# A change to a kernel

A Trainium2 kernel in raw Bass. Each change is traced through the code before it is run; then its result is given, and at the end why.

## The kernel

This version passes the check below. Parts that the changes do not touch are left out, as marked.

~~~python
from contextlib import ExitStack
import concourse.bass as bass
from concourse import mybir
F32 = mybir.dt.float32
F16 = mybir.dt.float16
BF16 = mybir.dt.bfloat16
I16 = mybir.dt.int16
I32 = mybir.dt.int32
ALU = mybir.AluOpType
ACT = mybir.ActivationFunctionType
AXIS = mybir.AxisListType
P = 128
# ... lines 13 to 22 left out
    def wait_ge(self, sem, value):
        if value > self.seen.get(sem, 0):
            self.eng.wait_ge(sem, value)
            self.seen[sem] = value
# ... lines 27 to 45 left out
def decoder_kernel(nc, x, skip, ctx_in, w_qkv, w_proj, k_turned, w_gate, w_up, w_down,
                   gate_scale, up_scale, down_scale, x1_dram, wq8_dram, out):
    V, S, G, T, Y = nc.vector, nc.scalar, nc.gpsimd, nc.tensor, nc.sync
    B, N, C = x.shape
    HEADS, D = 16, C // 16
    CB = C // P
    NT = N // P
    M_HEADS, M_POS = k_turned.shape[0], N // k_turned.shape[0]
    INNER = w_gate.shape[1]
    IB = INNER // P
    SCORE_SCALE = float(D) ** -0.5
    PAIRS = HEADS // 2
    HALVES = 2
    H_HEADS = HEADS // HALVES
    HP = PAIRS // HALVES
# ... lines 61 to 64 left out
    PIECE = 768
    PIECES = 2 * CB * INNER // PIECE
    NX, NPACK, NP = 8, 3, 3
    HIGH_ON_ACT = (1, 2, 3, 4, 5, 6, 7)
    with ExitStack() as ctx:
# ... lines 70 to 83 left out
        wmax = sb(ctx, "wmax", [P, 2, PIECES // 2], F32)
# ... lines 85 to 122 left out
        fw_pow = [q(f"fw_pow{i}", [P, PIECE], F32) for i in range(2)]
# ... lines 124 to 126 left out
        blockmax = [q(f"blockmax{i}", [P, PAIRS, 6], F32) for i in range(2)]
# ... lines 128 to 160 left out
        planes = q("planes", [P, 2, L], I16)
        vT = q("vT", [P, LB, MT], F32)
        kv_skip = q("kv_skip", [P, LB * B, M_POS], F32)
        g_skip = q("g_skip", [P, LB * B], F32)
        c_skip = q("c_skip", [P, LB, MT], F32)
        kv_all = [q(f"kv{i}", [P, LB, B, M_POS, M_POS], F32) for i in range(2)]
        kv = [kv_all[i // LB][:, i % LB] for i in range(2 * LB)]
        kv_sum = q("kv_sum", [P, B, M_POS, M_POS], F32)
        kv12 = q("kv12", [P, B, M_POS, M_POS], F32)
        shared = [q(f"shared{i}", [P, HALF], F32) for i in range(6)]
        toep_own = q("toep_own", [P, 3, P], F32)
        z = q("z", [P, HB, M_POS, M_POS], F32)
        oT = [q(f"oT{i}", [P, LB, MT], F32) for i in range(2)]
        fn = [q(f"fn{i}", [P, C], F32) for i in range(2)]
        fnh = q("fnh", [P, GROUP, C], F16)
        fnl = q("fnl", [P, GROUP, C], F16)
        fT = q("fT", [P, CB, 2, GN], F16)
        sil = [q(f"sil{i}", [P, GN], F32) for i in range(2)]
        fu = [q(f"fu{i}", [P, GN], F32) for i in range(2)]
        fuH = q("fuH", [P, IB, GN], F16)
        fuL = [q(f"fuL{i}", [P, GN], F16) for i in range(IB - 4)]
        with ExitStack() as down_prep:
            d_raw = [sb(down_prep, f"d_raw{i}", [P, C], F32) for i in range(2)]
            d_pow = [sb(down_prep, f"d_pow{i}", [P, C], F32) for i in range(2)]
        fuL += [q(f"fuL{i}", [P, GN], F16) for i in range(IB - 4, IB)]
        yo = [q(f"yo{i}", [P, C], F32) for i in range(2)]
        x1_head = x1_dram.rearrange("(b h i) c -> h b i c", h=M_HEADS, i=M_POS)
        out_head = out.rearrange("b (h i) c -> h b i c", h=M_HEADS)
        ctx_head = ctx_in.rearrange("b (h i) c -> h b i c", h=M_HEADS)
        const_done = signal("const_done")
        C_IDENT, C_BASE, C_MASKS, C_PART1, C_ONCE = 2, 8, 13, 17, 22
        tables_in = signal("tables_in")
        x_in, x1_out, x1_last = signals("x_in", 4), signals("x1_out", NX), signals("x1_last", NT)
        wraw_in = signals("wraw_in", 4)
        vec_step, act_step, pool_step = signal("vec_step"), signal("act_step"), signal("pool_step")
        stats_done, var_done, shift_done, xn_done = signal("stats"), signal("var"), signal("shift"), signal("xn")
        xmax_done, c_done, inv_done = signal("xmax"), signal("c"), signal("inv")
        xround_done, diag_done = signal("xround"), signal("diag")
        cbc_pe, cbc_done, xqT_pe, xqT_done = signal("cbc_pe"), signal("cbc"), signal("xqT_pe"), signal("xqT")
        wsum_dve, wsum_act, wtot_pe, wscale_done = signal("wsum_dve"), signal("wsum_act"), signal("wtot_pe"), signal("wscale")
        tern_dve, tern_act, wtr_pe = signal("tern_dve"), signal("tern_act"), signal("wtr_pe")
        wT_act, wT_dve = signal("wT_act"), signal("wT_dve")
        tab_pe, tab_done = signal("tab_pe"), signal("tab")
        qk_pe, qk_scaled, qk_high, qk_low = signal("qk_pe"), signal("qk_scaled"), signal("qk_high"), signal("qk_low")
        first_low = signal("first_low")
        packed = signals("packed", NPACK)
        v_pe, v_high, v_low = signal("v_pe"), signal("v_high"), signal("v_low")
        s_pe, max_done = signal("s_pe"), signal("max")
        negmax_done, mT_pe, mT_high, mT_low = signal("negmax"), signal("mT_pe"), signal("mT_high"), signal("mT_low")
        st_pe, exp_done = signal("st_pe"), signal("exp")
        high_act, high_dve, low_done = signal("p_high_act"), signal("p_high_dve"), signal("p_low")
        pv_pe, pv_out = signal("pv_pe"), signal("pv_out")
        o_mult, omax_done, ostep_done, oscale_done = signal("o_mult"), signal("omax"), signal("ostep"), signal("oscale")
        o_sum, o_round, c2_done = signal("o_sum"), signal("o_round"), signal("c2")
        oqT_pe, oqT_done = signal("oqT_pe"), signal("oqT")
        proj_pe, x1_done = signal("proj_pe"), signal("x1")
        fw_in, fw_stored = signals("fw_in", 2), signal("fw_stored")
        fw_mask, fw_pow_done, fw_scaled, fw_added, fw_taken = (signal("fw_mask"), signal("fw_pow"), signal("fw_scaled"),
                                                               signal("fw_added"), signal("fw_taken"))
        m_xin, m_cin, m_tin = signals("m_xin", GROUP), signal("m_cin"), signal("m_tin")
        m_xrows = signals("m_xrows", 2)
        m_toep, m_var, m_rstd, m_shift, m_v = (signal("m_toep"), signal("m_var"), signal("m_rstd"),
                                               signal("m_shift"), signal("m_v"))
        m_split, m_turned, m_ojoin, m_xsum = signal("m_split"), signal("m_turned"), signal("m_ojoin"), signal("m_xsum")
        m_ctr, m_cT, m_vtr, m_vT = signal("m_ctr"), signal("m_cT"), signal("m_vtr"), signal("m_vT")
        m_kvk, m_g, m_ck, m_oc = signal("m_kvk"), signal("m_g"), signal("m_ck"), signal("m_oc")
        m_kv, m_kvp, m_kvs = signal("m_kv"), signal("m_kvp"), signal("m_kvs")
        m_own, m_sh, m_shc = signal("m_own"), signal("m_sh"), signal("m_shc")
        m_y, m_zm, m_z, m_o, m_x2 = signal("m_y"), signal("m_zm"), signal("m_z"), signal("m_o"), signal("m_x2")
        gate_up_in = signal("gate_up_in")
        d_in = signals("d_in", 2)
        d_pow_done, d_added, d_taken = signal("d_pow"), signal("d_added"), signal("d_taken")
        mx_done, mall_done, bound_done = signal("mx"), signal("mall"), signal("bound")
        f_var, f_rstd, f_shift, f_n, f_nh, f_nl = (signal("f_var"), signal("f_rstd"), signal("f_shift"),
                                                   signal("f_n"), signal("f_nh"), signal("f_nl"))
        f_turned = signal("f_turned")
        f_tr, f_T, f_gu, f_silu, f_fuse = signal("f_tr"), signal("f_T"), signal("f_gu"), signal("f_silu"), signal("f_fuse")
        f_fh, f_fl, f_down, f_y, f_out = signal("f_fh"), signal("f_fl"), signal("f_down"), signal("f_y"), signal("f_out")
        f_stored = signals("f_stored", 2)
        PROB = HP + 2
# ... lines 241 to 247 stand in the diff
        NEXT_TURN_AT, NEXT_COPY_AT, NEXT_OUT_AT = (5, 6), (6, 7), 7
        def out_count(b, t):
# ... lines 250 to 256 stand in the diff
        def pair(t, lag):
            n = t - lag
            return n if 0 <= n < B * PAIRS else None
        def batches(t, begin, steps, first=0):
            for b in range(first, B):
                k = t - begin - b * PAIRS
# ... lines 263 to 269 stand in the diff
            at = (FIRST_V_SPLIT_AT if split else FIRST_V_AT) if b == 0 else (V_SPLIT_AT if split else V_AT)
            return at.index(k) if k in at else None
        def halves(t):
            for use in range(max(0, t // HP - 2), t // HP + 1):
# ... lines 274 to 284 stand in the diff
            if p in HIGH_ON_ACT:
                return high_act, b * len(HIGH_ON_ACT) + HIGH_ON_ACT.index(p) + 1
            other = [i for i in range(PAIRS) if i not in HIGH_ON_ACT]
            return high_dve, b * len(other) + other.index(p) + 1
        W_ORDER = (1, 0, 2, 3)
        def wT_by_act(i, ob):
            return i == 0 or (i >= 2 and ob % 2 == 0)
        def wT_copies(i, ob, by_act):
            done = W_ORDER[:W_ORDER.index(i)]
            return (sum(wT_by_act(j, o) == by_act for j in done for o in range(WB))
                    + sum(wT_by_act(i, o) == by_act for o in range(ob + 1)))
        def w_turned(i, ob):
            return WB * W_ORDER.index(i) + ob + 1
        def low_made(n):
            on_dve = len(FIRST_LOW_ON_DVE)
            if n in FIRST_LOW_ON_DVE:
                return first_low, FIRST_LOW_ON_DVE.index(n) + 1
            return qk_low, n + 1 - (on_dve if n >= 4 else 0)
        def turning(t):
            for i, at in ((2, V_WEIGHTS_AT), (3, PROJ_WEIGHTS_AT)):
                if t in at:
                    yield i, range(2 * at.index(t), 2 * at.index(t) + 2)
        def wT_ready(w, i):
            w.wait_ge(wT_act, wT_copies(i, WB - 1, True))
            w.wait_ge(wT_dve, wT_copies(i, WB - 1, False))
        def qk_groups(s):
            return s % 2, 2 * (s // 2)
        def wait_packed(w, b):
            w.wait_ge(packed[b % NPACK], 16 * 4 * R * (b // NPACK + 1))
        def projected(w):
            w.wait_ge(xqT_pe, 2 * B)
            w.wait_ge(cbc_pe, B)
            w.wait_ge(qk_scaled, 4 * B)
            w.wait_ge(qk_high, 4 * B)
            w.wait_ge(*low_made(4 * B - 1))
            w.wait_ge(v_pe, 2 * B)
            for b in range(B - NPACK, B):
                wait_packed(w, b)
        def scored(w):
            projected(w)
            w.wait_ge(s_pe, B * PAIRS)
            w.wait_ge(st_pe, B * PAIRS)
        def x1_stored_but_two(w):
            for b in range(B - NX, B - 2):
                w.wait_ge(x1_out[b % NX], 16 * (b // NX + 1))
        def x1_stored(w, t):
            x1_stored_but_two(w)
            w.wait_ge(x1_last[t], 32)
        def part1_done(w):
            for t in range(NT):
                x1_stored(w, t)
            for h in range(2):
                w.wait_ge(m_xrows[h], 32)
            w.wait_ge(fw_stored, 16 * PIECES)
            w.wait_ge(fw_pow_done, PIECES)
            w.wait_ge(fw_taken, PIECES)
        HEAD_STEPS = 2 * LB
        GROUP_STEPS = GROUP * HEAD_STEPS
        NORM_STEPS, UNITS, UNIT_STEPS = 7, 2 * IB + 2 * GROUP, 2 * IB + 2 * GROUP + 3
        GROUP_NORM_AT = GROUP_STEPS + 2
        UNIT_AT = GROUP_NORM_AT + NORM_STEPS
        MIX_STEPS = M_HEADS * HEAD_STEPS
        ALL_STEPS = UNIT_AT + (GROUPS - 1) * GROUP_STEPS + UNIT_STEPS
        DOWN_ORDER = [(t, half) for j in range(0, GROUP, 2) for half in range(2) for t in (j, j + 1)]
        DOWN_END = [2 * IB + DOWN_ORDER.index((t, 1)) for t in range(GROUP)]
        PREPARE_STEPS = 9
        SHARED_FROM, SHARED_STEPS, SHARED_ROWS = GROUP + 1, 6, (0, 2, 1, 3)
        def row_bank(n):
            if n < 2 * LB * GROUP:
                return (y_bank + gu_tiles + [shared_bank])[n % 6]
            return y_bank[n % 2]
        def n_shared(h, s):
            return SHARED_STEPS * (h - SHARED_FROM) + s + 1
        def row_of(h, s):
            return SHARED_ROWS[s // 2]
        SCALE_DOWN_AT = 20
        def groups(g, begin, steps):
            for gi in range(GROUPS):
                k = g - begin - gi * GROUP_STEPS
                if 0 <= k < steps:
# ... lines 365 to 400 left out
        def tensor_program(tensor):
# ... lines 402 to 454 left out
            def row_max(n):
                b, p = divmod(n, PAIRS)
# ... lines 457 to 474 left out
            def probabilities(n):
                b, p = divmod(n, PAIRS)
# ... lines 477 to 495 left out
            def weigh(n):
                b, p = divmod(n, PAIRS)
# ... lines 498 to 547 left out
            for t in STEPS:
# ... lines 549 to 557 left out
                for b, k in batches(t, FINISH, 14):
# ... lines 559 to 583 left out
                for b, k in batches(t, NORM_AT, LOAD_AHEAD + 11, 2):
                    for j in range(2):
                        if k == LOAD_AHEAD + X_TURN_AT[j]:
                            turn_xq(b, j)
                    if k == LOAD_AHEAD + 9:
# ... lines 589 to 593 left out
            w.wait_ge(max_done, B * PAIRS)
# ... lines 595 to 707 left out
        def vector_program(vector):
# ... lines 709 to 776 left out
            def split_v(b, t):
# ... lines 778 to 781 left out
                if b >= 3:
                    w.wait_ge(pv_pe, PAIRS * (b - 2))
# ... lines 784 to 789 left out
            def take_max(n):
                b, p = divmod(n, PAIRS)
# ... lines 792 to 806 left out
                nt, bank = nmT[use % 2], misc1.of["mT", use]
                w.wait_ge(mT_high, use + 1)
                V.tensor_tensor(nt[32:64, :], bank[0:32, 0:N], nt[0:32, :], ALU.subtract).then_inc(mT_low, 1)
            def high_part(n):
                w.wait_ge(exp_done, n + 1)
                if n >= NP:
                    w.wait_ge(pv_pe, n - NP + 1)
                V.tensor_copy(pH[n % NP][:], pT[n % NP][:]).then_inc(high_dve, 1)
            def finish(b, k):
                osmall = osmalls[b % 2]
                am, step, inv, c2 = (osmall[:, NT * j:NT * (j + 1)] for j in range(4))
                rl = osmall[:, 4 * NT:4 * NT + NT * HEADS].rearrange("p (t h) -> p t h", t=NT)
                if k == 0:
                    w.wait_ge(pv_out, PAIRS * (b + 1))
                    raw = oraw[b % 2]
                    V.reciprocal(rl, raw[:, :, :, D])
                    chain.step(V.tensor_tensor(raw[:, 0, :, 0:D], raw[:, 0, :, 0:D], raw[:, 0, :, VW:VW + D], ALU.add))
                elif k == 1:
                    chain.wait()
                    w.wait_ge(o_sum, b + 1)
                    if b > 0:
                        w.wait_ge(oqT_pe, 2 * b)
                    V.tensor_tensor(o_sb[:, :, 0:C].rearrange("p t (h d) -> p t h d", d=D), oraw[b % 2][:, :, :, 0:D], rl.unsqueeze(3).broadcast_to([P, NT, HEADS, D]),
                                    ALU.mult).then_inc(o_mult, 1)
                elif k == 2:
                    w.wait_ge(o_mult, b + 1)
                    if b >= 2:
                        w.wait_ge(ostep_done, b - 1)
                    V.tensor_reduce(out=am, in_=o_sb[:], op=ALU.max, axis=AXIS.X, apply_absolute_value=True).then_inc(omax_done, 1)
                elif k == 3:
                    w.wait_ge(ostep_done, b + 1)
                    V.reciprocal(inv, step).then_inc(oscale_done, 1)
                for t in range(NT):
                    if k == X1_AT[t] and b < B - 2:
                        w.wait_ge(c2_done, b + 1)
                        add_out(b, t)
            def add_out(b, t):
                xs, c2 = x_sb[b % NX], osmalls[b % 2][:, NT * 3:NT * 4]
                w.wait_ge(proj_pe, out_count(b, t))
                V.scalar_tensor_tensor(out=xs[:, t, :], in0=misc1.of["proj", b, t][:], scalar=c2[:, t:t + 1],
                                       in1=xs[:, t, :], op0=ALU.mult, op1=ALU.add).then_inc(x1_done, 1)
            def finish_last():
                b = B - 1
                osmall, raw = osmalls[b % 2], oraw[b % 2]
                am, step, inv, c2 = (osmall[:, NT * j:NT * (j + 1)] for j in range(4))
                rl = osmall[:, 4 * NT:4 * NT + NT * HEADS].rearrange("p (t h) -> p t h", t=NT)
                w.wait_ge(pv_out, PAIRS * B)
                chain.step(V.reciprocal(rl, raw[:, :, :, D]))
                chain.step(V.tensor_tensor(raw[:, 0, :, 0:D], raw[:, 0, :, 0:D], raw[:, 0, :, VW:VW + D], ALU.add))
                chain.wait()
                w.wait_ge(oqT_pe, 2 * b)
                w.wait_ge(ostep_done, b - 1)
                for t in range(NT):
                    if t == 1:
                        w.wait_ge(o_sum, B)
                    V.tensor_tensor(o_sb[:, t, 0:C].rearrange("p (h d) -> p h d", d=D), raw[:, t, :, 0:D],
                                    rl[:, t, :].unsqueeze(2).broadcast_to([P, HEADS, D]), ALU.mult).then_inc(o_mult, 1)
                    w.wait_ge(o_mult, b + t + 1)
                    V.tensor_reduce(out=am[:, t:t + 1], in_=o_sb[:, t, :], op=ALU.max, axis=AXIS.X,
                                    apply_absolute_value=True).then_inc(omax_done, 1)
                    if t == 0:
                        w.wait_ge(ostep_done, b + 1)
                        V.reciprocal(inv[:, 0:1], step[:, 0:1]).then_inc(oscale_done, 1)
                        w.wait_ge(c2_done, b)
                        add_out(b - 1, 0)
                w.wait_ge(ostep_done, b + 2)
                V.reciprocal(inv[:, 1:2], step[:, 1:2]).then_inc(oscale_done, 1)
                w.wait_ge(c2_done, b + 1)
                add_out(b, 0)
                add_out(b - 1, 1)
            def mask_piece(n):
                wT_ready(w, 3)
                w.wait_ge(fw_in[n % 2], 16 * (n // 2 + 1))
                if n >= 2:
                    w.wait_ge(fw_taken, n - 1)
                V.tensor_scalar(fw_pow[n % 2][:].bitcast(I32), fw_raw[n % 2][:].bitcast(I32), EXPONENT, None,
                                ALU.bitwise_and).then_inc(fw_mask, 1)
            def clamp_piece(n):
                m, at = divmod(n, PIECES // 2)
                w.wait_ge(fw_mask, n + 1)
                V.tensor_scalar(fw_pow[n % 2][:], fw_pow[n % 2][:], FP8_MIN_NORMAL, None, ALU.max, ALU.max,
                                accum_out=wmax[:, m, at:at + 1]).then_inc(fw_pow_done, 1)
            def weight_bound():
                chain.step(V.tensor_reduce(out=mx[:, 0:2], in_=wmax[:], op=ALU.max, axis=AXIS.X))
                w.wait_ge(tab_done, 1)
                chain.wait()
                V.tensor_reduce(out=mx[:, 2:4], in_=cols[:, 0:2 * IB].rearrange("p (m b) -> p m b", m=2), op=ALU.max,
                                axis=AXIS.X, apply_absolute_value=True).then_inc(mx_done, 1)
            stats_in(0)
            w.wait_ge(tab_pe, 1)
            V.tensor_copy(cols[:], misc1.of["tab"][:, 0:2 * IB]).then_inc(tab_done, 1)
            magnitude(0, WB, 0)
            max_in(0)
            magnitude(2, WB // 2, 2)
            scale_in(0)
            weight_scale(4, 3, 0, 0)
            ternary(1)
            chain.step(V.tensor_tensor(ws[:, 4:5], ws[:, 0:1], ws[:, 0:1], ALU.mult))
            chain.wait()
            V.tensor_scalar(ws[:, 4:5], ws[:, 4:5], SCORE_SCALE, None, ALU.mult).then_inc(wscale_done, 1)
            copy_weights(1)
            stats_in(1)
            chain.step(V.tensor_scalar(o_sb[:, :, C], ones[:, 0:NT], ws[:, 1:2], EPS, ALU.mult, ALU.mult))
            for g2 in range(4):
                scale_qk(0, g2)
            for g2 in FIRST_LOW_ON_DVE:
                low_first(g2)
            max_in(1)
            scale_in(1)
            stats_in(2)
            magnitude(3, WB, 4)
            for t in STEPS:
                if (n := pair(t, 1)) is not None:
                    take_max(n)
                for use, k in halves(t):
                    if k == 0:
                        join_max(use)
                for i, blocks in turning(t - 1):
                    copy_weights(i, blocks)
                if t == OUT_SCALE_AT:
                    ternary(2)
                if t == OUT_SCALE_AT + 1:
                    weight_scale(1, 1, 2, 1)
                    w.wait_ge(wscale_done, 3)
                    chain.step(V.tensor_tensor(ws[:, 5:6], ws[:, 0:1], ws[:, 2:3], ALU.mult))
                if (n := pair(t, HIGH)) is not None and n % PAIRS not in HIGH_ON_ACT:
                    high_part(n)
                for b, k in batches(t, FINISH, 14):
                    if b < B - 1:
                        finish(b, k)
                    elif k == 0:
                        finish_last()
                for b, k in project_steps(t):
                    if 1 <= k < 5:
                        scale_qk(b, k - 1)
                    if (i := v_step(b, k, True)) is not None:
                        split_v(b, i)
                for b, k in batches(t, NORM_AT, LOAD_AHEAD + 11, 2):
                    if k == LOAD_AHEAD and b > 2:
                        stats_in(b)
                    elif k == LOAD_AHEAD + 4:
                        max_in(b)
                    elif k == LOAD_AHEAD + 5:
                        scale_in(b)
                for use, k in halves(t):
                    if k == 1:
                        low_max(use)
                if (n := piece(t, MASK_AT)) is not None:
                    mask_piece(n)
                if (n := piece(t, CLAMP_AT)) is not None:
                    clamp_piece(n)
                if t == WEIGHT_BOUND_AT:
                    weight_bound()
            scored(w)
            def prepare(h, k):
                xs, sm = x_grp[h // GROUP % 3][:, h % GROUP, :], mstat[h % 2]
                mean, var, rstd, opposite = (sm[:, 6 + j:7 + j] for j in range(4))
                if k == 0:
                    w.wait_ge(m_xin[h % GROUP], 16 * (h // GROUP + 1))
                    if h < 2:
                        w.wait_ge(m_xrows[h], 32)
                    else:
                        w.wait_ge(m_v, h - 1)
                    chain.step(V.bn_stats(sm[:, 0:6], xs))
                    chain.wait()
                    chain.step(V.bn_aggr(sm[:, 6:8], sm[:, 0:6]))
# ... lines 973 to 1111 left out
        def scalar_program(scalar):
# ... lines 1113 to 1200 left out
            def weighed(n):
                b, p = divmod(n, PAIRS)
# ... lines 1203 to 1251 left out
            def scale_piece(n):
                w.wait_ge(fw_pow_done, n + 1)
# ... lines 1254 to 1295 left out
            for t in STEPS:
# ... lines 1297 to 1305 left out
                if (n := pair(t, HIGH)) is not None and n % PAIRS in HIGH_ON_ACT:
                    high_part(n)
                for b, k in batches(t, FINISH, 14):
# ... lines 1309 to 1315 left out
                for b, k in batches(t, NORM_AT, LOAD_AHEAD + 11, 2):
                    if k == LOAD_AHEAD + 1:
                        moments(b)
                    if k == LOAD_AHEAD + 3:
                        normalise(b)
                    if k == LOAD_AHEAD + 5:
                        step_in(b)
                    for i in range(NT):
                        if k == LOAD_AHEAD + X_ROUND_AT[i]:
                            round_in(b, i)
                    if k == LOAD_AHEAD + 8:
                        diagonal(b)
                    for j in range(2):
                        if k == LOAD_AHEAD + X_COPY_AT[j]:
                            copy_xqT(b, j)
                    if k == LOAD_AHEAD + 10:
# ... lines 1332 to 1335 left out
                if (n := piece(t, FACTOR_AT)) is not None:
# ... lines 1337 to 1465 left out
        def gpsimd_program(gpsimd):
# ... lines 1467 to 1520 left out
            def sum_parts(b):
                raw = oraw[b % 2]
                w.wait_ge(pv_out, PAIRS * (b + 1))
# ... lines 1524 to 1539 left out
            for t in STEPS:
                if (n := pair(t, LOW)) is not None:
                    low_part(n)
                for b, k in batches(t, FINISH, 1):
# ... lines 1544 to 1547 left out
                for b, k in batches(t, NORM_AT, LOAD_AHEAD + 11, 2):
                    if k == LOAD_AHEAD + 2:
                        power_in(b)
                if (n := piece(t, ADD_AT)) is not None:
                    add_piece(n)
                if (n := piece(t, TAKE_AT)) is not None:
# ... lines 1554 to 1687 left out
        def sync_program(sync):
# ... lines 1689 to 1693 left out
            def pack_qk(b):
# ... lines 1695 to 1700 left out
                if b >= NPACK:
                    w.wait_ge(st_pe, PAIRS * (b - NPACK + 1))
# ... lines 1703 to 1714 left out
            def load_piece(n):
                if n >= PIECES:
                    return
                m, at = divmod(n, PIECES // 2)
# ... lines 1719 to 1723 left out
            def store_piece(n):
                m, at = divmod(n, PIECES // 2)
# ... lines 1726 to 1747 left out
            for t in STEPS:
                for b, k in batches(t, FINISH, 14):
# ... lines 1750 to 1754 left out
                for b, k in batches(t, NORM_AT, LOAD_AHEAD + 11, 4):
# ... lines 1756 to 1760 left out
                if (n := piece(t, STORE_AT)) is not None:
# ... lines 1762 to 1881 left out
~~~

## The check

Each version is built for the chip and then run in the instruction-level simulator with its race detector on. The run must end, and the outputs must be finite and agree with the reference within bounds. A version can fail by a data race, a semaphore race, a deadlock, NaN or inf, wrong values, a read of memory that it has not written, or a refusal by the build. The simulator fills memory that was never written with NaN and refuses most reads of bytes that still belong to an earlier tile.

## Change 1, to the kernel above

~~~diff
--- before.py
+++ after.py
@@ -241,7 +241,7 @@
         EXP, HIGH, LOW, WEIGH, WEIGHED = (PROB + i for i in (1, 2, 3, 4, 5))
         FINISH = WEIGHED + PAIRS
         LOAD_AHEAD = 3
-        NORM_AT, PROJECT_AT = -2 * PAIRS - 8 - LOAD_AHEAD, -PAIRS - 5
+        NORM_AT, PROJECT_AT = -2 * PAIRS - 10 - LOAD_AHEAD, -PAIRS - 7
         PREFETCH_AT, PREFETCHED_AT = B * PAIRS - 2, B * PAIRS + PROB
         STEPS = range(PROJECT_AT, B * PAIRS + FINISH + 5)
         OUT_ROUND_AT, OUT_TURN_AT, OUT_COPY_AT, OUT_AT, X1_AT = (4, 5), (6, 7), (7, 8), (10, 11), (11, 12)
@@ -250,7 +250,7 @@
             return 2 * b + t + 1 if b < B - 2 else 2 * (B - 2) + 2 * t + b - (B - 2) + 1
         X_ROUND_AT, X_TURN_AT, X_COPY_AT = (6, 7), (8, 9), (9, 10)
         V_AT, V_SPLIT_AT = (13, 15), (14, 16)
-        FIRST_V_AT, FIRST_V_SPLIT_AT = (17, 19), (18, 20)
+        FIRST_V_AT, FIRST_V_SPLIT_AT = (18, 19), (19, 20)
         V_WEIGHTS_AT, PROJ_WEIGHTS_AT, LOAD_PIECES_AT = (1, 2), (3, 5), 6
         OUT_SCALE_AT, OUT_SIGN_AT = -1, 1
         FIRST_LOW_ON_DVE = (2, 3)
@@ -263,7 +263,7 @@
                 if 0 <= k < steps:
                     yield b, k
         def project_steps(t):
-            for b, k in batches(t, PROJECT_AT, PAIRS + 13):
+            for b, k in batches(t, PROJECT_AT, PAIRS + 15):
                 if b > 0 or k >= PAIRS:
                     yield b, k
         def v_step(b, k, split):
@@ -274,11 +274,11 @@
                 k = t - (use + 1) * HP
                 if 0 <= k < 4 and use < HALVES * B:
                     yield use, k
-        MASK_AT, CLAMP_AT, FACTOR_AT, ADD_AT, TAKE_AT, STORE_AT = 2, 3, 4, 11, 12, 13
+        MASK_AT, CLAMP_AT, FACTOR_AT, ADD_AT, TAKE_AT, STORE_AT = 0, 1, 2, 9, 10, 11
         WEIGHT_BOUND_AT, REDUCE_AT = (PIECES - 1) * PAIRS + CLAMP_AT + 1, (B - 1) * PAIRS + FINISH + 1
         def piece(t, at):
             n, k = divmod(t - at, PAIRS)
-            return n if k == (0 if n else 6) and 0 <= n < PIECES else None
+            return n if k == (0 if n else 7) and 0 <= n < PIECES else None
         wq8 = wq8_dram.rearrange("m n p c -> m (n p c)").rearrange("m (n p c) -> m n p c", p=P, c=PIECE)
         def high_done(n):
             b, p = divmod(n, PAIRS)
~~~

### Trace

1. The diff, hunk by hunk.
 - Hunk 1: `NORM_AT` and `PROJECT_AT` each drop by 2. It touches x loads, `xqT`, q/k scaling and `packed`.
 - Hunk 2: batch 0's V goes from (17, 19) to (18, 19), its split to (19, 20). It touches `v_pe` and the `misc1` PSUM uses.
 - Hunk 3: the project window grows from 21 to 23 values of k.
 - Hunk 4: the six piece steps drop by 2, and piece 0's offset goes from 6 to 7. It touches `fw_*`, `wmax` and `WEIGHT_BOUND_AT`.

2. Constants. `PAIRS` = 8, `HP` = 4, `PROB` = 6, `HIGH` = 8, `LOW` = 9, `WEIGH` = 10, `FINISH` = 19. `NORM_AT` goes -27 to -29 and `PROJECT_AT` -13 to -15. `STEPS` starts at `PROJECT_AT`, so the first k of batch 2's norm is -2 both before and after. Nothing is cut off at the start.

3. Can an x load overtake the store of its slot? With `NX` = 8, the load of b moves from 8b-27 to 8b-29. The add of b-8 comes at 8(b-8)+19+11 or 12, that is 8b-34 or 8b-33, still earlier. The load's own wait is left out, but the order of the steps is not inverted.

4. V of batch 0 runs at t = -15+18 = 3 and 4, its splits at 4 and 5. V weights turn at t = 1, 2 and Vector and Scalar copy them at 2, 3, before the split at 4. Later batches run V at 8b-2 and 8b, with splits at 8b-1 and 8b+1. `w.wait_ge(pv_pe, PAIRS * (b - 2))` needs the pair weighed at 8(b-2)-1+10 = 8b-7, so that wait is met. The largest split k, 20, lies inside 23. The `misc1` assignment is left out.

5. Packing: `w.wait_ge(st_pe, PAIRS * (b - NPACK + 1))` needs a pair from about t = 8(b-2)-1+6 = 8b-11. The tensor program reaches that without packed data of b, which is first used at 8b. No cycle appears.

6. Pieces by hand. Mask runs at 7, 8, 16, 24; clamp at 8, 9, 17; add at 16, 17, 25; take at 17, 18, 26; store at 18, 19. Does `w.wait_ge(fw_taken, n - 1)` deadlock for n = 2? Vector at step 16 waits for the GPSIMD take of step 17. That step first does `low_part(8)`, whose high part Vector makes at 16 before `mask_piece` in the loop. Add 1 needs scaling from Scalar step 10. `power_in(5)` at 16 follows from stats at step 14. The take can arrive, so the printed order has no cycle.

7. Mask 2 also needs `fw_in[0]` at 32. The place of that load is left out; if it sits beside store 0 at sync step 18, the finish of batch 0 starts only at 19 and nothing printed there needs Vector beyond 16. Add 1 now precedes take 0 in GPSIMD order, but `fw_pow` and `fw_raw` alternate by n % 2, so the swap touches separate slots of these two.

8. `mask_piece(0)` at 7 calls `wT_ready(w, 3)`. The projection weights turn at 3, 5 and Vector and Scalar copy them at 4, 6, so it closes.

9. Is the last `wmax` column complete when `weight_bound` reads it? With m = PIECES-1, clamp writes `accum_out=wmax[:, m, at:at + 1]` at the end of step 8m+1, and the reduce comes at 8m+2. Its first line is `chain.step(V.tensor_reduce(out=mx[:, 0:2], in_=wmax[:], ...))`, with no wait on `fw_pow_done`. `chain.wait()` comes only after it. Trainium skill, "VectorE: DVE Perf Modes": a same-engine read after write is not made safe by the drain after every DVE op.

10. Which wait could cover it before? The old pair was clamp at 8m+3 and bound at 8m+4. In step 8m+4 `halves` gives k = 0, so `join_max` ran between them, directly after `take_max`, and its inputs come from that `take_max`; a wait on that later Vector instruction would also cover the clamp. At 8m+2, `halves` gives k = 2: neither `join_max` nor `low_max` runs. `low_max` at 8m+1 stands before the clamp in the loop.

11. What remains between at 8m+2: `take_max`, `scale_qk(b, 0)` (project k = 1) and `max_in` (norm k = 7). Finish k is 7 or 15, which does nothing. The three bodies are left out; the inputs they appear to need come from Tensor and Scalar work that does not depend on the last clamp. No printed line that Vector runs between the last clamp and this read waits for the clamp.

12. Weighing: the schedule shifts and the piece pipeline close on deadlock as far as printed. The read of `wmax` by `weight_bound` has lost the only evident covering step. The forecast is a data race on `wmax`, with doubt because hidden bodies may hold a covering wait.

Verdict before the run: it fails with a data race (chance of passing: 42 in 100).

### Result

The version failed with a data race.

~~~text
RaceCondition: Single-core race (core 0)
READ(wmax) without proper synchronization with prior op WRITE(wmax) which is DVE instruction #601, but this READ is only synchronized with DVE instructions through #598.
Prior Instruction I-11322 : DVE TensorScalarPtr wait:S[fw_mask]>=16 out=[dt.float32@fw_pow1_set:[[768, 128], [1, 768]], dt.float32@wmax_set+15:[[16, 128], [1, 1]]] in=[dt.float32@fw_pow1_set:[[768, 128], [1, 768]], 0.015625] op0=AluOpType.max reverse0=False op1=AluOpType.max reverse1=False apply_transpose=False is_tensor_scalar_addr=False is_scalar_tensor_tensor=False is_tensor_tensor_scan=False negate_second_output=False  update:S[fw_pow]++1
Current Instruction I-11325 : DVE TensorReduce out=[dt.float32@mx_set:[[4, 128], [1, 2]]] in=[dt.float32@wmax_set:[[16, 128], [8, 2], [1, 8]]] op=AluOpType.max axis=AxisListType.X  update:S[vec_step]++1
~~~

## Trying a fix

Step 9 found this fault. The write is the clamp of piece 15, `wait:S[fw_mask]>=16`, Vector instruction #601, into `wmax_set+15`; the read is the first `tensor_reduce` of `weight_bound`, synchronized only through #598. That clamp increments `fw_pow_done` to `PIECES`, so the reduce needs this count before it.

~~~diff
--- before.py
+++ after.py
@@ -888,4 +888,5 @@
                                 accum_out=wmax[:, m, at:at + 1]).then_inc(fw_pow_done, 1)
             def weight_bound():
+                w.wait_ge(fw_pow_done, PIECES)
                 chain.step(V.tensor_reduce(out=mx[:, 0:2], in_=wmax[:], op=ALU.max, axis=AXIS.X))
                 w.wait_ge(tab_done, 1)
~~~

The wait counts all 16 clamps, and Vector issues every clamp before `weight_bound`, so the reduce follows the last write of `wmax` and no deadlock can come from it. The wait adds no increment and no space. What remains is a second race that the first one hid, in the shifted schedule: the `misc1` uses, the piece buffers or the projection at the left-out lines. The stop came late in the main loop, which makes that less likely. Chance of passing: 85 in 100.

The patched version passed the check.

The pass confirms that the added wait closes the race and that nothing behind it stops the check; the patched version was not run on a chip. The patch cures the fault: `PIECES` is the clamp's own final count, so it adds no order beyond what the read needs. All of change 1 stays. Moving `WEIGHT_BOUND_AT` back to step 124 would only restore a likely cover by `join_max`. The pass does not prove each hunk alone.

## Why change 1 failed

The rule that decides: on Vector, a same-engine read after write needs a wait or an explicit drain; the VectorE page of the Trainium skill says that the drain after every DVE op does not make it safe, and the simulator's message reports this READ as without proper synchronization.

Before the change the clamp and the bound stood at steps 123 and 124. At 124 `halves` gives k = 0, and the wait in `join_max` on `take_max` results was the likely protection; its body is left out.

That page also says one intervening DVE op removed the measured stale read; a `take_max` probably lies between, so harm on a chip is unclear.

The trace in hindsight. The forecast was right. Steps 9 and 10 decided it and hold: no wait on `fw_pow_done` before the first read of `wmax`, and no `join_max` or `low_max` between the clamp and the bound. With m = 15 the steps recount to 121 and 122.

Step 10 guessed the wait inside `join_max`, whose body is left out, and took B to be at least 16, which use 30 needs. Step 11 rested on left-out bodies and on B: at step 122 `scale_qk` with k = 1 needs b = 17 and `max_in` with k = 7 needs b = 18, and B is not printed. Steps 5 and 7 leaned on unseen lines too.

The result settles that nothing hidden covered the clamp. The patched version's pass settles, for the simulator, the deadlock doubts of steps 5 to 7.

To carry over. When a change moves steps of a software schedule, check each same-engine read after write whose only cover was a wait made by some other instruction between the two, and recount whether that instruction still runs there at the new step.
